# A change to a kernel

A Trainium2 kernel in raw Bass for eight cores. Each change is traced through the code before it is run; then its result is given, and at the end why.

## The inputs

From the reference program:

~~~python
kernel_name = 'mk_conv_seq_d2_conv_nhwc256_r4_4aea4e'
~~~

The reference program's inputs, by name, type and shape, before any split over the cores:

~~~text
x: float32 [32, 56, 56, 64]
L0_conv_kernel: float32 [3, 3, 64]
L1_conv_afno_w1: float32 [2, 16, 4, 32]
L1_conv_afno_b1: float32 [2, 16, 32]
L1_conv_afno_w2: float32 [2, 16, 32, 4]
L1_conv_afno_b2: float32 [2, 16, 4]
L1_conv_wq: float32 [64, 64]
L1_conv_bq: float32 [64]
L1_conv_wk: float32 [64, 64]
L1_conv_bk: float32 [64]
L1_conv_wv: float32 [64, 64]
L1_conv_bv: float32 [64]
L1_conv_lnk_g: float32 [8, 8]
L1_conv_lnk_b: float32 [8, 8]
L1_conv_lnv_g: float32 [8, 8]
L1_conv_lnv_b: float32 [8, 8]
L1_conv_wo: float32 [64, 64]
L1_conv_bo: float32 [64]
L1_conv_w_up: float32 [512, 64]
L1_conv_b_up: float32 [512]
L1_conv_w_down: float32 [64, 512]
L1_conv_b_down: float32 [64]
L1_conv_n1_g: float32 [64]
L1_conv_n1_b: float32 [64]
L1_conv_n2_g: float32 [64]
L1_conv_n2_b: float32 [64]
L1_conv_n3_g: float32 [64]
L1_conv_n3_b: float32 [64]
~~~

## The kernel

This version passes the check below. Parts that the changes do not touch are left out, as marked.

~~~python
from contextlib import ExitStack
import numpy as np
# ... lines 3 to 9 stand in the diff
B, H, W, C = 32, 56, 56, 64
CORES = 8
BC = B // CORES
PAIRS = BC // 2
TOK = H * W
KW = W // 2 + 1
FREQ = KW * H
NB, EXP, HEADS = 16, 8, 8
BS, DH = C // NB, C // HEADS
HID = BS * EXP
RELU_DVE = [(1, 3, 5, 7)] * 8
FF = C * EXP
EPS, LAM = 1e-5, 0.01
P = 128
BANK = 512
T2 = 2 * W
NT = H // 2
CH = 8 * W
NCH = TOK // CH
QUARTERS = [(0, 7), (7, 7), (14, 7), (21, 8)]
KW_JOBS = [j for k, n in QUARTERS for j in ((k, 4), (k + 4, n - 4))]
assert sum(n for _, n in QUARTERS) == KW
STEPS = [(n, b) for n in range(len(QUARTERS)) for b in range(2)]
HC = 2 * NB * HID // P
ROW_TILES = P // 32
CHUNK_OF = [2 * (j % ROW_TILES) + j // ROW_TILES for j in range(HC)]
ST_BANKS = [(len(STEPS) * HC + g) % 6 for g in range(6)] + [6, 7]
UC = FF // P
KV_JOBS = NT // 2
KV_AHEAD, KV_LAG = 6, 6
# ... lines 40 to 51 stand in the diff
VALUES_DVE = tuple(range(0, KV_JOBS, 3)) + (KV_JOBS - 1,)
NEXT_TAPS = (1, 2, 2, 2, 1, 0, 0)
ZW = KW * 2
DW = 2 * ZW
KP = (KW + 1) // 2
HS = 64
TAPS = [(dy, dx) for dy in range(3) for dx in range(3) if (dy, dx) != (1, 1)]
def constants():
    def angle(a, b, n):
        return 2 * np.pi * ((np.outer(a, b)) % n) / n
    k_w, k_h, pos = np.arange(KW), np.arange(H), np.arange(W)
# ... lines 63 to 82 left out
    sign = np.tile([[1.0], [-1.0]], (C, 1))
    same_image = np.kron(np.eye(2), np.ones((C, C)))
    centre = np.eye(P) - same_image / C
    same_head = np.kron(np.eye(P // DH), np.ones((DH, DH)))
    def sum_to_first(n):
        rest, first = np.eye(n), np.zeros((n, n))
        rest[0, 1:], rest[0, 0], first[:, 0] = -1, 0, 1
        return rest, first
    head_rest, head_first = (np.kron(np.eye(P // DH), m) for m in sum_to_first(DH))
    image_rest, image_first = (np.kron(np.eye(2), m) for m in sum_to_first(C))
# ... lines 93 to 99 left out
def laid_out(w):
    f = np.float32
    out = {}
    def pair_col(v):
        return np.tile(np.asarray(v).reshape(C), 2).reshape(P, 1)
    def pair_diag(m):
        z = np.zeros((P, P), f)
        z[:C, :C] = m
        z[C:, C:] = m
# ... lines 109 to 113 left out
    l1 = np.zeros((C, 2, 2, 2, 2, HID), f)
    l2 = np.zeros((2, 2, HID, HC, 2, 16), f)
    for n in range(NB):
        c, blk = n // 2, n % 2
        rows = slice(n * BS, (n + 1) * BS)
        cols = slice(n * BS - (c // 2) * 16, (n + 1) * BS - (c // 2) * 16)
# ... lines 120 to 135 left out
    for n in ("lnk_g", "lnk_b"):
        out["r_" + n] = np.broadcast_to(np.tile(np.asarray(w["L1_conv_" + n]).reshape(C), 2), (P, P))
    w_up, w_down = np.asarray(w["L1_conv_w_up"]), np.asarray(w["L1_conv_w_down"])
    out["w_up"] = np.tile(w_up.T, (2, 1))
    out["b_up"] = np.asarray(w["L1_conv_b_up"]).reshape(UC, P).T
    out["w_down"] = w_down.T.reshape(UC, P, C).transpose(1, 0, 2).reshape(P, UC * C)
    out["w_n3_b0"] = np.concatenate([np.asarray(w["L1_conv_n3_b"]), np.zeros(C, f)]).reshape(P, 1)
    return {n: np.ascontiguousarray(v, dtype=f) for n, v in out.items()}
GROUPS = {
    "first": ("k_eye", "k_eye32", "w_conv", "w_cols", "k_centre", "k_dft_w"),
# ... lines 146 to 150 left out
def packed(arrays):
    joined, places = {}, {}
    for group, names in GROUPS.items():
        at, parts = 0, []
        for n in names:
            a = arrays[n]
            parts.append(np.concatenate([a, np.zeros((P - a.shape[0], a.shape[1]), a.dtype)]))
            places[n] = (group, at, a.shape)
            at += a.shape[1]
# ... lines 160 to 162 left out
def build(nc, x, out, groups, places):
    ctx = ExitStack()
    with ctx:
        def sb(name, shape, dt=F32):
            return ctx.enter_context(nc.sbuf_tensor(name, shape, dt))
        stored = ctx.enter_context(nc.semaphore("stored"))
        sems = []
        def sem(name):
            s = ctx.enter_context(nc.semaphore(name))
            sems.append(s)
            return s
        big = sb("big", [P, 2 * 2 * UC * CH])
        used = groups["prep"].shape[1]
        group_sb = {"first": sb("first_w", list(groups["first"].shape)), "kept": sb("kept_w", list(groups["kept"].shape)),
                    "prep": big[:, 0:used]}
        wt = {n: group_sb[group][0:shape[0], at:at + shape[1]] for n, (group, at, shape) in places.items()}
        eye = wt["k_eye"]
        v_fix, v_first, wo_c, rest_g, k_sel, v_sel, o_sel = (big[:, used + n * P:used + (n + 1) * P] for n in range(7))
        kv_c = big[:, used + 7 * P:used + 9 * P]
        l1_w = sb("l1_w", [P, 2 * P])
        up_w = sb("up_w", [P, FF])
        col = {n: wt["w_cols"][:, i:i + 1] for i, n in enumerate(
            ["n1_g", "n1_b", "n2_g", "n2_b", "n3_g", "n3_b", "bq", "bk", "bv", "bo", "lnv_g", "lnv_b", "b_down"])}
        kv_w = sb("kv_w", [P, 2 * P])
        wo_v, wq_g, gc = sb("wo_v", [P, P]), sb("wq_g", [P, P]), sb("gc", [P, P])
        cb0, qb = sb("cb0", [P, 1]), sb("qb", [P, 1])
        y_b = sb("y_b", [P, 1])
        kvb_col = sb("kvb_col", [P, 2])
        up_b = sb("up_b", [P, UC])
        shrink_lo, over_b = sb("shrink_lo", [P, 1]), sb("over_b", [P, 1])
        dc_b, dc_s = sb("dc_b", [P, 1]), sb("dc_s", [P, 1])
        xin = sb("xin", [P, TOK])
        x1 = sb("x1", [P, TOK])
        flat = sb("flat", [P, H * ZW])
        zw = flat[:, :].rearrange("p (k h r) -> p k h r", h=H, r=2)
        x3 = flat[:, 0:TOK]
        tk = sb("tk", [P, 2 * KP * P])
        tk_tile = tk[:, :].rearrange("p (t c) -> p t c", c=P)
        tk_part = tk[:, :].rearrange("p (k r c) -> p k r c", k=KP, c=P)
        parts = sb("parts", [P, 4 * FREQ])
        f_sb = parts[:, 0:2 * FREQ]
        f_mov = parts[:, 2 * FREQ:4 * FREQ].rearrange("p (b f) -> p b f", f=FREQ)
        ostage = sb("ostage", [P, TOK])
        diag = ostage[:, 0:(len(TAPS) + 1) * 32]
        u_sb = sb("u_sb", [P, U_SLOTS, CH])
# ... lines 208 to 213 stand in the diff
            "p (n c) -> p n c", c=BANK)
        vhat = sb("vhat", [P, 3, 2, P])
        khat = sb("khat", [P, 3, 2, P + 2])
        sx = sb("sx", [P, 2 * KW * HS])
        spec = sx[:, :].rearrange("p (b k h) -> p b k h", b=2, h=HS)
        vw = sx[:, 0:2 * FREQ].rearrange("p (h k r) -> p h k r", h=H, r=2)
        sq = sb("sq", [P, 2, BANK])
        over = sq
        ln_sum, ln_std, ln_rstd = (sb("ln_" + n, [P, NT * 2]) for n in ("sum", "std", "rstd"))
# ... lines 223 to 229 stand in the diff
        ps = ctx.enter_context(nc.psum_tensor("ps", [P, 8, BANK], F32))
        first_in, mid_in, top_in, low_in, prep_in, kept_in, x1_in = (
            sem(n) for n in ("first_in", "mid_in", "top_in", "low_in", "prep_in", "kept_in", "x1_in"))
        diag_out, conv_mm, conv_act, tap_out, conv_pool = (
            sem(n) for n in ("diag_out", "conv_mm", "conv_act", "tap_out", "conv_pool"))
        eps_set, w_mm, w_act, w_sel, w_sign, w_fold_mm = (
            sem(n) for n in ("eps_set", "w_mm", "w_act", "w_sel", "w_sign", "w_fold_mm"))
        ones_out = sem("ones_out")
        x_in, conv_done = sem("x_in"), sem("conv_done")
        ln1_mm, ln1_out, ln1_sq, ln1_sum, ln1_std, ln1_rstd, x_norm = (
            sem(n) for n in ("ln1_mm", "ln1_out", "ln1_sq", "ln1_sum", "ln1_std", "ln1_rstd", "x_norm"))
        dw_mm, dw_out, dc_in, zw_ready, zt_mm, zt_act, zt_dve, dh_mm, f_act, f_dve = (
            sem(n) for n in ("dw_mm", "dw_out", "dc_in", "zw_ready", "zt_mm", "zt_act", "zt_dve", "dh_mm", "f_act", "f_dve"))
        v_dve, v_pool = sem("v_dve"), sem("v_pool")
        m_in = [sem(f"m_in{n}") for n in range(len(QUARTERS))]
        l1_mm, relu_act, relu_dve, l2_mm, over_out, spec_out = (
            sem(n) for n in ("l1_mm", "relu_act", "relu_dve", "l2_mm", "over_out", "spec_out"))
        st_mm, st_act, st_dve, ih_mm, v_out, vt_mm, vt_act, vt_dve, iw_mm, x2_out = (
            sem(n) for n in ("st_mm", "st_act", "st_dve", "ih_mm", "v_out", "vt_mm", "vt_act", "vt_dve", "iw_mm", "x2_out"))
        ln2_mm, ln2_sq, ln2_sum, ln2_std, ln2_rstd, ln2_out, x3_mm, x3_out = (
            sem(n) for n in ("ln2_mm", "ln2_sq", "ln2_sum", "ln2_std", "ln2_rstd", "ln2_out", "x3_mm", "x3_out"))
        kv_mm, kc_out, kv_sqd, kv_summed, kv_stdd, kv_rstdd, k_hat, kv_acc = (
# ... lines 252 to 259 stand in the diff
        assert len(all_sems) == len(sems)
        def bank(b, n, parts=P):
            return ps[0:parts, b, 0:n]
        def quarter(n):
            k, m = QUARTERS[n]
            return slice(k * H, (k + m) * H)
        def st_pairs(g):
            return range(2 * g, min(2 * g + 2, KP))
        def moved(b, ri, cols):
            return f_mov[ri:P:2, b, cols], f_sb[b * C:(b + 1) * C, ri * FREQ + cols.start:ri * FREQ + cols.stop]
        def frequencies(g):
            first, n = KW_JOBS[g]
            return (f_sb.rearrange("p (r k h) -> p k r h", r=2, h=H)[:, first:first + n],
                    bank(g, n * T2).rearrange("p (k r h) -> p k r h", r=2, h=H))
        def wait_values(eng, t):
            on_dve = sum(job <= t for job in VALUES_DVE)
# ... lines 276 to 279 left out
        def norm_values(eng, t, done):
            src, by = head_tiles(t, 1)
            eng.tensor_tensor(vhat[0:T2, t % 3, :, :].rearrange("p s (h d) -> p s h d", d=DH)[:, :, :, 1:],
                              src[:, :, :, 1:], by.broadcast_to([T2, 2, P // DH, DH - 1]), ALU.mult)\
               .then_inc(done, 1)
# ... lines 285 to 299 left out
        def wait_hid_slot(eng, step, half):
            if step >= 2:
                eng.wait_ge(l2_mm, 2 * (step - 2) + half + 1)
        def wait_relu(eng, job):
            step, c = divmod(job, HC)
# ... lines 305 to 307 left out
            else:
                eng.wait_ge(relu_act, job + 1 - on_dve)
        def wait_u(eng, c):
            if c < U_ACT:
                eng.wait_ge(u_act, c + 1)
            else:
                eng.wait_ge(u_dve, c + 1 - U_ACT)
        def wait_u_slot(eng, c):
            if c >= U_SLOTS:
                eng.wait_ge(up_mm, 2 * UC * (c - U_SLOTS + 1))
                eng.wait_ge(res_out, c - U_SLOTS + 1)
        def wait_shared(eng, even, odd, job):
            if job % 2 == 0:
                eng.wait_ge(even, job // 2 + 1)
            else:
                eng.wait_ge(odd, job // 2 + 1)
# ... lines 324 to 329 left out
        def taps_from(row):
            all_pixels = TAPS.index((0, 1) if row else (2, 1))
            return [all_pixels] + [t for t in range(len(TAPS)) if t != all_pixels]
        def tap_regions(i, row, n):
            (r0, r1, c0, c1), src = tap_area(taps_from(row)[i], row, n)
            to, image = (a[:, :].rearrange("p (h w) -> p h w", w=W)[:, r0:r1, c0:c1] for a in (x1, xin))
            assert i or (r0, r1, c0, c1) == (row, row + n, 0, W)
            return to, to if i else image, src
# ... lines 338 to 343 left out
        def conv_tap(dve, i, row, n):
            to, before, src = tap_regions(i, row, n)
            dve.scalar_tensor_tensor(to, src, tap_weight(i, row), before, ALU.mult, ALU.add).then_inc(conv_done, 1)
        def squares_sum(dve, g, squares, summed):
            dve.tensor_reduce(ln_sum[0:T2, g * 8:(g + 1) * 8], squares.rearrange("p (n c) -> p n c", c=C), AX_X, ALU.add)\
               .then_inc(summed, 1)
        def deviations(act, first, last, done):
            at = slice(first * 8, last * 8)
            act.activation(ln_std[0:T2, at], ln_sum[0:T2, at], ACT.Sqrt, bias=eps[0:T2, :]).then_inc(done, 1)
        def inverses(dve, first, last, done):
            at = slice(first * 8, last * 8)
            dve.reciprocal(ln_rstd[0:T2, at], ln_std[0:T2, at]).then_inc(done, 1)
# ... lines 356 to 369 left out
        def ln1_square(act, g):
# ... lines 371 to 373 left out
            act.activation(sq[0:T2, g % 2, :], bank(NEXT_BANKS[g % 2], BANK, T2), ACT.Square, scale=C ** -0.5)\
                .then_inc(ln1_sq, 1)
        def ln1_squares_sum(dve, g):
            dve.wait_ge(ln1_sq, g + 1)
            dve.tensor_copy(tk[0:T2, g * BANK:(g + 1) * BANK], bank(NEXT_BANKS[g % 2], BANK, T2)).then_inc(ln1_out, 1)
            squares_sum(dve, g, sq[0:T2, g % 2, :], ln1_sum)
        def ln1_norm(dve, g):
            tiles = tk[0:T2, g * BANK:(g + 1) * BANK].rearrange("p (n c) -> p n c", c=C)
            dve.wait_ge(ln1_out, g + 1)
            dve.tensor_tensor(tiles, tiles, ln_rstd[0:T2, g * 8:(g + 1) * 8].unsqueeze(2).broadcast_to([T2, 8, C]),
                              ALU.mult).then_inc(x_norm, 1)
# ... lines 385 to 393 left out
        def row_transform_copy(act, g):
            act.wait_ge(dw_mm, g + 1)
            act.activation(zw[:, :, 8 * g:8 * g + 8, :].rearrange("p k h r -> p h k r"),
                           bank(DW_BANKS[g % 5], 4 * DW).rearrange("p (h k r) -> p h k r", h=8, r=2), ACT.Copy,
                           scale=col["n1_g"]).then_inc(dw_out, 1)
# ... lines 399 to 401 left out
        POOL_ROWS = (48, 8)
# ... lines 403 to 416 left out
        with nc.Block() as block:
            @block.sync
            def _(sp):
                sp.dma_start(group_sb["first"][:, :], groups["first"]).then_inc(first_in, 16)
                for row, n, arrived in X_PARTS:
                    at = slice(row * W, (row + n) * W)
                    sp.dma_start(xin[:, at], x[0, :, at]).then_inc(arrived, 16)
# ... lines 424 to 430 left out
            def _(pool):
                pool.memset(eps[:, :], EPS).then_inc(eps_set, 1)
# ... lines 433 to 439 left out
                for t in range(len(TAPS)):
# ... lines 441 to 443 left out
                    to, before, _ = tap_regions(t, *POOL_ROWS)
                    pool.tensor_tensor(to, before, tap_product(t, *POOL_ROWS, product_place(t)), ALU.add).then_inc(conv_pool, 1)
# ... lines 446 to 451 left out
            def _(pe):
                def conv_taps():
                    for t in range(-1, len(TAPS)):
                        for c in range(4):
# ... lines 456 to 462 left out
                            for r in range(4):
                                lanes = slice(32 * r, 32 * r + 32)
                                to = ps[32 * c:32 * c + 32, r, 0:CH].rearrange("p (h w) -> p h w", w=W)[:, r0:r1, c0:c1]
# ... lines 466 to 495 left out
                def folded_weights():
                    pe.wait_ge(w_sel, 2)
                    pe.wait_ge(dw_out, LN1_BANKS.index(FOLD_BANK) + 1)
# ... lines 499 to 523 left out
            def _(act):
                act.wait_ge(eps_set, 1)
                act.activation(ln_std[:, 0:1], eps[:, :], ACT.Sqrt)
                def conv_copy(r):
                    act.wait_ge(conv_mm, 1)
                    act.activation(conv_place(r), bank(r, CH), ACT.Copy).then_inc(conv_act, 1)
# ... lines 530 to 538 left out
                def spectrum_copy(i):
                    act.wait_ge(dw_mm, i + 1)
                    h = 8 * LN1_ORDER[i]
                    act.activation(zw[:, :, h:h + 8, :].rearrange("p k h r -> p h k r"),
                                   bank(LN1_BANKS[i], 4 * DW).rearrange("p (h k r) -> p h k r", h=8, r=2), ACT.Copy,
                                   scale=col["n1_g"]).then_inc(dw_out, 1)
# ... lines 545 to 588 left out
                for t in range(len(TAPS)):
                    _, _, src = tap_regions(t, *POOL_ROWS)
                    act.activation(tap_product(t, *POOL_ROWS, product_place(t)), src, ACT.Copy,
                                   scale=tap_weight(t, POOL_ROWS[0])).then_inc(tap_out, 1)
# ... lines 593 to 624 left out
            def _(dve):
# ... lines 626 to 639 left out
                dve.tensor_tensor(diag[:, 32:].rearrange("p (t c) -> p t c", c=32),
                                  wt["k_eye32"].unsqueeze(1).broadcast_to([P, len(TAPS), 32]),
                                  wt["w_conv"].unsqueeze(2).broadcast_to([P, len(TAPS), 32]), ALU.mult).then_inc(diag_out, 1)
# ... lines 643 to 665 left out
        for pair in range(PAIRS):
            final = pair == PAIRS - 1
            with nc.Block() as block:
                @block.sync
                def _(sp):
# ... lines 671 to 678 left out
                    for c, n in STORES:
                        at = slice(c * CH, (c + n) * CH)
                        sp.wait_ge(o_out, c + n)
                        sp.dma_start(out[pair, :, at], ostage[:, at]).then_inc(stored, 16)
                @block.tensor
                def _(pe):
# ... lines 685 to 694 left out
                    def layer1(step, sub):
# ... lines 696 to 699 left out
                        for g in range(ROW_TILES):
                            job = step * HC + sub * ROW_TILES + g
                            if job < 6:
                                wait_shared(pe, f_act, f_dve, job)
                            else:
                                wait_relu(pe, job - 6)
# ... lines 706 to 708 left out
                    def layer2(step, half):
# ... lines 710 to 714 left out
                        for last in (2, 3):
                            wait_relu(pe, step * HC + half * ROW_TILES + last)
                        for q in range(ROW_TILES):
                            j = half * ROW_TILES + q
                            c = CHUNK_OF[j]
                            mm = pe.matmul(ps[32 * q:32 * q + 32, 6 + step % 2, 0:cols],
                                           wt["w_l2"][:, c * 32:(c + 1) * 32], f_hid[:, step % 2, j, 0:cols],
                                           start=(half == 0), stop=(half == 1))
                        mm.then_inc(l2_mm, 1)
                    def spectrum_transposes(g):
                        if g < 6:
                            job = len(STEPS) * HC - 6 + g
                            wait_relu(pe, job)
                            last = min(max(2 * k + 1 for k in st_pairs(g)), KW - 1)
                            pe.wait_ge(spec_out, max(i + 1 for i, (n, _) in enumerate(STEPS) if QUARTERS[n][0] <= last))
                        else:
                            pe.wait_ge(spec_out, len(STEPS))
                        for k in st_pairs(g):
                            n = pair_rows(k)
                            for b in range(2):
                                o, at = ((k % 2) * 2 + b) * P, (b * KW + 2 * k) * HS
                                mm = pe.transpose(ps[0:n, ST_BANKS[g], o:o + P], sx[:, at:at + n], eye[:, :])
# ... lines 737 to 750 left out
                    for part in range(4):
                        wait_shared(pe, st_act, st_dve, 2 * part)
                        wait_shared(pe, st_act, st_dve, 2 * part + 1)
                        last = [ks[-1] for _, ks, _ in inverse_banks(part)]
                        for i in range(4):
                            for ri, name in enumerate(("k_idft_re", "k_idft_im")):
                                for odd in range(2):
                                    k = 8 * part + 2 * i + odd
                                    if k < KW:
                                        rows = slice(odd * HS, odd * HS + H)
# ... lines 761 to 763 left out
                                        if ri == 1 and k in last:
                                            mm.then_inc(ih_mm, 1)
                    pe.wait_ge(v_out, 8)
                    for g in range(NT // 4):
# ... lines 768 to 771 left out
                    def kv(t):
                        pe.wait_ge(x3_out, min(t + 1, NCH))
                        if t >= 6:
                            pe.wait_ge(kc_out, t - 5)
                        for s in range(2):
                            at = (2 * t + s) * T2
                            mm = pe.matmul(ps[0:T2, t % 6, s * 2 * P:(s + 1) * 2 * P], x3[:, at:at + T2],
                                           kv_w[:, :], start=True, stop=True)
                        mm.then_inc(kv_mm, 1)
                    def keep_busy(n):
                        for _ in range(n):
                            pe.matmul(bank(7, 2 * P), wt["k_centre"][:, :], wt["w_down"][:, 0:2 * P], start=True, stop=True)
                    def kv_products(t):
                        pe.wait_ge(k_hat, t + 1)
                        wait_values(pe, t)
                        for s in range(2):
                            mm = pe.matmul(bank(6, P + 2), vhat[0:T2, t % 3, s, :], khat[0:T2, t % 3, s, :],
                                           start=(t == 0 and s == 0), stop=(t == KV_JOBS - 1 and s == 1))
                        mm.then_inc(kv_acc, 1)
                    for t in range(NT // 4 + 5):
                        if t < NT // 4:
# ... lines 793 to 797 left out
                        if 2 <= t < NT // 4 + 2:
                            g = t - 2
                            pe.wait_ge(x2_out, g + 1)
                            for s in range(4):
                                at = (4 * g + s) * T2
                                mm = pe.matmul(ps[0:T2, g, s * P:(s + 1) * P], x1[:, at:at + T2],
# ... lines 804 to 815 left out
                    for t in range(KV_AHEAD, KV_JOBS + KV_LAG):
                        if t < KV_JOBS:
                            kv(t)
                        if t >= KV_LAG:
                            kv_products(t - KV_LAG)
                        if t >= KV_JOBS:
                            keep_busy(1)
                    keep_busy(1)
                    pe.wait_ge(kvt_ready, 1)
                    pe.matmul(bank(0, P), kvt[:, :], wo_v[:, :], start=True, stop=True).then_inc(t1_mm, 1)
                    keep_busy(1)
                    pe.wait_ge(t1_out, 1)
# ... lines 828 to 834 stand in the diff
                            mm = pe.transpose(ps[:, XT_BANK, s * T2:(s + 1) * T2], tk_tile[0:T2, 4 * c + s, :],
                                              eye[0:T2, 0:T2])
                        mm.then_inc(ut_mm, 1)
                    pe.wait_ge(mix_ready, 1)
                    for g in range(NT // 4):
                        for s in range(4):
# ... lines 841 to 856 stand in the diff
                                wait_u(pe, c)
                            rows = slice(b * C, (b + 1) * C)
                            pe.matmul(bank(UP_BANKS[job], CH), up_w[rows, u * P:(u + 1) * P], u_sb[rows, c % U_SLOTS, :],
                                      start=True, stop=True).then_inc(up_mm, 1)
                    def down(c, u):
                        pe.wait_ge(gelu_out, 2 * UC * c + 2 * u + 2)
                        if u == 0 and DOWN_BANKS[c] == XT_BANK:
                            wait_u(pe, NCH - 1)
# ... lines 865 to 871 stand in the diff
                            mm = pe.matmul(ps[b * C:(b + 1) * C, DOWN_BANKS[c], 0:CH],
                                           wt["w_down"][:, u * C:(u + 1) * C], m_hid[:, c % 2, 2 * u + b, :],
# ... lines 874 to 880 stand in the diff
                                up(c, (2 * u, 2 * u + 1))
                            if half == 0 and c + 1 < NCH:
                                u_transposes(c + 1)
                            if (c, half) == (LN1_FROM, 0) and not final:
                                pe.wait_ge(ln3_out, NT // 4)
# ... lines 886 to 892 stand in the diff
                        down(NCH - 1, u)
                    if not final:
                        pe.wait_ge(gelu_out, NCH * 2 * UC)
                        pe.wait_ge(o_out, LN1_FROM)
                        for g in range(NT // 4):
                            row_transform(pe, g)
                @block.scalar
                def _(act):
                    for g in range(0, 8, 2):
                        first, n = KW_JOBS[g]
                        act.wait_ge(zt_mm, g + 1)
                        act.activation(tk_tile[0:T2, first:first + n, :],
                                       bank(g, n * P, T2).rearrange("p (k c) -> p k c", c=P), ACT.Copy).then_inc(zt_act, 1)
                    for g in range(0, 8, 2):
# ... lines 907 to 909 left out
                        act.activation(*frequencies(g), ACT.Copy).then_inc(f_act, 1)
                    def hidden(step, half):
                        cols = QUARTERS[STEPS[step][0]][1] * H
                        wait_hid_slot(act, step, half)
                        for c in range(half * ROW_TILES, (half + 1) * ROW_TILES):
                            if c not in RELU_DVE[step]:
                                job = step * HC + c
                                act.wait_ge(l1_mm, job + 1)
                                act.activation(f_hid[:, step % 2, c, 0:cols], bank(job % 6, cols), ACT.Relu,
                                               bias=wt["b_l1"][:, CHUNK_OF[c]:CHUNK_OF[c] + 1]).then_inc(relu_act, 1)
                    def above(step):
# ... lines 921 to 924 left out
                        act.activation(over[:, step % 2, 0:cols], bank(6 + step % 2, cols), ACT.Relu,
                                       bias=over_b[:, :]).then_inc(over_out, 1)
                    def spectrum_copies(g):
                        act.wait_ge(st_mm, g + 1)
                        for k in st_pairs(g):
                            cp = act.activation(*st_copy(k), ACT.Copy)
# ... lines 931 to 940 left out
                    for g in range(0, NT // 4, 2):
                        act.wait_ge(vt_mm, g + 1)
                        act.activation(tk[0:DW, g * BANK:(g + 1) * BANK], bank(g, BANK, DW), ACT.Copy).then_inc(vt_act, 1)
                    def kv_square(t):
# ... lines 945 to 947 left out
                        act.activation(kv_sq[0:T2, t % 4, :], bank(t % 6, BANK, T2), ACT.Square, scale=DH ** -0.5)\
                            .then_inc(kv_sqd, 1)
                    def kv_copy(t):
# ... lines 951 to 953 left out
                        act.activation(kc[0:T2, t % 6, :], bank(t % 6, BANK, T2), ACT.Copy).then_inc(kc_out, 1)
                    def kv_deviation(t):
# ... lines 956 to 958 left out
                        act.activation(kv_std[0:T2, t % 2, :], kv_sum[0:T2, t % 2, :], ACT.Sqrt, bias=eps[0:T2, :])\
                            .then_inc(kv_stdd, 1)
                    for t in range(NT // 4 + 3):
                        if t < NT // 4:
# ... lines 963 to 965 left out
                            act.activation(sq[0:T2, t % 2, :], bank(t, BANK, T2), ACT.Square, scale=C ** -0.5).then_inc(ln2_sq, 1)
                        if 1 <= t <= NT // 4:
                            act.wait_ge(ln2_sum, t)
                            deviations(act, t - 1, t, ln2_std)
                        if t >= 3:
                            g = t - 3
                            act.wait_ge(x3_mm, g + 1)
                            act.activation(x3[:, g * CH:(g + 1) * CH], bank(g, CH), ACT.Copy).then_inc(x3_out, 1)
                        if t >= 6:
                            kv_square(t - 6)
                            kv_copy(t - 6)
                        if t >= 8:
                            kv_deviation(t - 8)
                    for t in range(2, KV_JOBS):
                        if t + 2 < KV_JOBS:
                            kv_square(t + 2)
                        kv_deviation(t)
                        if t + 2 < KV_JOBS:
# ... lines 984 to 1005 stand in the diff
                            job = c * 2 * UC + j
# ... lines 1007 to 1014 stand in the diff
                    if not final:
                        act.wait_ge(ln1_sum, NT // 4)
                        deviations(act, 0, NT // 4, ln1_std)
                        for g in range(NT // 4):
                            row_transform_copy(act, g)
                @block.vector
                def _(dve):
                    for g in range(1, 8, 2):
                        first, n = KW_JOBS[g]
                        dve.wait_ge(zt_mm, g + 1)
                        dve.tensor_copy(tk_tile[0:T2, first:first + n, :],
                                        bank(g, n * P, T2).rearrange("p (k c) -> p k c", c=P)).then_inc(zt_dve, 1)
                    dve.wait_ge(dh_mm, 1)
                    dve.tensor_scalar(ps[:, 0, 0:1], ps[:, 0, 0:1], dc_s[:, :], None, ALU.add).then_inc(dc_in, 1)
# ... lines 1029 to 1032 left out
                    dve.tensor_scalar(zw[:, 0, :, 0], zw[:, 0, :, 0], dc_b[:, :], None, ALU.add).then_inc(zw_ready, 1)
                    def hidden(step, half):
                        cols = QUARTERS[STEPS[step][0]][1] * H
                        wait_hid_slot(dve, step, half)
                        for c in range(half * ROW_TILES, (half + 1) * ROW_TILES):
                            if c in RELU_DVE[step]:
                                job = step * HC + c
                                dve.wait_ge(l1_mm, job + 1)
                                dve.tensor_scalar(f_hid[:, step % 2, c, 0:cols], bank(job % 6, cols),
                                                  wt["b_l1"][:, CHUNK_OF[c]:CHUNK_OF[c] + 1], 0.0, ALU.add, ALU.max)\
                                   .then_inc(relu_dve, 1)
                    def shrink(step):
                        n, b = STEPS[step]
                        first, count = QUARTERS[n]
                        src, above = (a.rearrange("p (k h) -> p k h", h=H) for a in (
                            bank(6 + step % 2, count * H), over[:, step % 2, 0:count * H]))
                        dve.wait_ge(over_out, step + 1)
                        dve.scalar_tensor_tensor(spec[:, b, first:first + count, 0:H], src, shrink_lo[:, :], above,
# ... lines 1051 to 1066 left out
                    for part in range(4):
                        for i, (_, ks, held) in enumerate(inverse_banks(part)):
                            at = slice(ks[0], ks[-1] + 1, 2)
                            rows = vw[:, :, at, :].rearrange("p h k r -> p k h r")
                            dve.wait_ge(ih_mm, 2 * part + i + 1)
                            dve.tensor_tensor(rows, bank(held, len(ks) * T2).rearrange("p (k h r) -> p k h r", h=H, r=2),
                                              zw[:, at, :, :], ALU.add).then_inc(v_out, 1)
                    for g in range(1, NT // 4, 2):
                        dve.wait_ge(vt_mm, g + 1)
                        dve.tensor_copy(tk[0:DW, g * BANK:(g + 1) * BANK], bank(g, BANK, DW)).then_inc(vt_dve, 1)
                    def kv_squares_sum(t):
# ... lines 1078 to 1080 left out
                        dve.tensor_reduce(kv_sum[0:T2, t % 2, :],
                                          kv_sq[0:T2, t % 4, :].rearrange("p (n c) -> p n c", c=DH), AX_X, ALU.add)\
# ... lines 1083 to 1095 left out
                    for t in range(NT // 4 + 3):
                        if t < NT // 4:
                            at = slice(t * CH, (t + 1) * CH)
                            dve.wait_ge(iw_mm, t + 1)
                            dve.tensor_tensor(x1[:, at], bank(t, CH), x1[:, at], ALU.add).then_inc(x2_out, 1)
                        if 2 <= t < NT // 4 + 2:
                            a = t - 2
                            dve.wait_ge(ln2_sq, a + 1)
                            squares_sum(dve, a, sq[0:T2, a % 2, :], ln2_sum)
                        if t >= 3:
                            g = t - 3
                            dve.wait_ge(ln2_std, g + 1)
                            inverses(dve, g, g + 1, ln2_rstd)
                            dve.wait_ge(ln2_rstd, g + 1)
                            dve.tensor_tensor(
                                tk[0:T2, g * BANK:(g + 1) * BANK].rearrange("p (n c) -> p n c", c=C)[:, :, 1:],
                                bank(g, BANK, T2).rearrange("p (n c) -> p n c", c=C)[:, :, 1:],
                                ln_rstd[0:T2, g * 8:(g + 1) * 8].unsqueeze(2).broadcast_to([T2, 8, C - 1]), ALU.mult)\
# ... lines 1114 to 1121 left out
                        if t >= 2 and t - 2 in VALUES_DVE:
                            values(t - 2)
                    dve.wait_ge(kv_acc, KV_JOBS)
                    dve.tensor_tensor(kv_masked[:, :], bank(6, P), gk[:, :], ALU.mult).then_inc(kv_chain, 1)
                    dve.wait_ge(kv_chain, 1)
                    dve.scalar_tensor_tensor(kvt[:, :], bk[:, :], ps[:, 6, P:P + 1], kv_masked[:, :],
                                             ALU.mult, ALU.add).then_inc(kvt_ready, 1)
                    dve.wait_ge(t1_mm, 1)
                    dve.tensor_copy(t1[:, :], bank(0, P)).then_inc(t1_out, 1)
                    dve.wait_ge(mix_mm, 1)
# ... lines 1132 to 1145 stand in the diff
                        dve.wait_ge(ut_mm, c + 1)
                        wait_u_slot(dve, c)
                        dve.tensor_copy(u_sb[:, c % U_SLOTS, :], bank(XT_BANK, CH)).then_inc(u_dve, 1)
                    def output(c):
                        at = slice(c * CH, (c + 1) * CH)
# ... lines 1151 to 1165 stand in the diff
                                if t == 0:
                                    dve.wait_ge(x_in, 16)
                                    dve.wait_ge(ln2_mm, NT // 4)
                                else:
                                    dve.wait_ge(conv_done, t)
                                conv_tap(dve, t, 0, 8 * NEXT_DVE)
                            taps_done += NEXT_TAPS[c]
                        if c >= 1 and (final or c < LN1_FROM):
                            output(c - 1)
                        if not final:
                            for u in range(UC):
                                if c >= LN1_FROM and u == UC - 1:
                                    output(c - 1)
                                if (c - LN1_FROM) * UC + u in range(NT // 4):
                                    ln1_squares_sum(dve, (c - LN1_FROM) * UC + u)
                    if not final:
                        dve.wait_ge(ln1_std, 1)
                        inverses(dve, 0, NT // 4, ln1_rstd)
                        dve.wait_ge(ln1_rstd, 1)
                        for g in range(NT // 4):
                            ln1_norm(dve, g)
                    output(NCH - 1)
                @block.gpsimd
                def _(pool):
                    for t in range(NT // 4):
                        pool.wait_ge(iw_mm, t + 1)
                        pool.memset(tk[0:T2, t * BANK:(t + 1) * BANK].rearrange("p (n c) -> p n c", c=C)[:, :, 0:1], 1.0)\
                            .then_inc(ones_out, 1)
                    for t in range(KV_JOBS):
# ... lines 1195 to 1199 left out
                        pool.tensor_tensor(khat[0:T2, t % 3, :, 0:P].rearrange("p s (h d) -> p s h d", d=DH), src,
                                           by.broadcast_to([T2, 2, P // DH, DH]), ALU.mult).then_inc(k_hat, 1)
                        if t not in VALUES_DVE:
                            norm_values(pool, t, v_pool)
                    def residual(c):
# ... lines 1205 to 1207 left out
                        pool.tensor_scalar(ostage[:, c * CH:(c + 1) * CH], u_sb[:, c % U_SLOTS, :], col["n3_g"], y_b[:, :],
                                           ALU.mult, ALU.add).then_inc(res_out, 1)
                    if final:
                        for c in range(NCH):
                            residual(c)
                    else:
                        rows = (8 * NEXT_DVE, H - 8 * NEXT_DVE)
                        pool.wait_ge(x_in, 16)
                        pool.wait_ge(ln2_mm, NT // 4)
                        for t in range(len(TAPS)):
                            if t >= 3:
                                residual(t - 3)
                            to, before, src = tap_regions(t, *rows)
# ... lines 1221 to 1223 left out
                            pool.tensor_scalar(product, src, tap_weight(t, rows[0]), None, ALU.mult).then_inc(tap_out, 1)
                            pool.wait_ge(tap_out, t + 1)
                            pool.tensor_tensor(to, before, product, ALU.add).then_inc(conv_pool, 1)
                        for c in range(len(TAPS) - 3, NCH):
# ... lines 1228 to 1233 left out
def kernel(**inputs):
# ... lines 1235 to 1237 left out
    images = np.asarray(inputs["x"]).reshape(CORES, PAIRS, 2, TOK, C).transpose(0, 1, 2, 4, 3)
# ... lines 1239 to 1246 left out
    result = np.stack([r.results[core]["out_0_dram"] for core in range(CORES)]).reshape(B, C, TOK)
    return np.ascontiguousarray(result.transpose(0, 2, 1)).reshape(B, H, W, C)
~~~

## The check

Each version is built for the chip and then run in the instruction-level simulator with its race detector on. The run must end, and the outputs must be finite and agree with the reference within bounds. A version can fail by a data race, a semaphore race, a deadlock, NaN or inf, wrong values, a read of memory that it has not written, or a refusal by the build. The simulator fills memory that was never written with NaN and refuses most reads of bytes that still belong to an earlier tile.

## Change 1, to the kernel above

~~~diff
--- before.py
+++ after.py
@@ -3,7 +3,7 @@
 import concourse.bass as bass
 import concourse.mybir as mybir
 F32 = mybir.dt.float32
-F32R = mybir.dt.float32r
+I32 = mybir.dt.int32
 ALU = mybir.AluOpType
 ACT = mybir.ActivationFunctionType
 AX_X = mybir.AxisListType.X
@@ -40,12 +40,13 @@
 LN1_FROM = NCH - 2
 XT_BANK = 0
 DOWN_BANKS = (7, 6, 7, 6, 7, 0, 1)
-UP_FIRST = [7, 2, 1, 3, 4, 2, 1, 3]
-UP_LAST = [2, 3, 4, 7]
-UP_BANKS = UP_FIRST + [1 + (job + 3) % 4 for job in range(len(UP_FIRST), NCH * 2 * UC - len(UP_LAST))] + UP_LAST
+UP_FIRST = [1, 2, 3, 4, 5, 6, 1, 2]
+UP_LAST = [3, 4, 7, 2]
+UP_BANKS = UP_FIRST + [1 + (job + 2) % 4 for job in range(len(UP_FIRST), NCH * 2 * UC - len(UP_LAST))] + UP_LAST
 U_SLOTS = 3
-U_ACT = 2
-LN3_ORDER = (0, 2, 1, 3, 4, 5, 6)
+U_ACT = 1
+LN3_BATCHES = ((0, 2), (2, 7))
+NEWTON_STEPS = 3
 NEXT_BANKS = (5, 6)
 NEXT_DVE = NCH - 2
 STORES = ((0, 3), (3, 2), (5, 1), (6, 1))
@@ -208,6 +209,7 @@
         big = big[:, :].rearrange("p (n u t) -> p n u t", n=2, t=CH)
         f_hid = big
         m_hid = big
+        x4_sq = big[:, 1, :, :].rearrange("p u t -> p (u t)").rearrange("p (g c) -> p g c", c=BANK)
         kc = big[:, 0, 0:7, :].rearrange("p a b -> p (a b)")[:, 0:6 * BANK].rearrange(
             "p (n c) -> p n c", c=BANK)
         kv_sq = big[:, 1, 0:5, :].rearrange("p a b -> p (a b)")[:, 0:4 * BANK].rearrange(
@@ -223,7 +225,8 @@
         kv_sum, kv_std = (sb("kv_" + n, [P, 2, BANK // DH]) for n in ("sum", "std"))
         tap_p = sb("tap_p", [P, (NCH - NEXT_DVE) * CH])
         kv_rstd = sb("kv_rstd", [P, 4, BANK // DH])
-        eps = sb("eps", [P, 1])
+        eps, gelu_ready = sb("eps", [P, 1]), sb("gelu_ready", [P, 1])
+        ln_half, ln_prod = sb("ln_half", [P, NT * 2]), sb("ln_prod", [P, NT * 2])
         kv_masked, kvt = sb("kv_masked", [P, P]), sb("kvt", [P, P])
         t1 = sb("t1", [P, P])
         mix = sb("mix", [P, P])
@@ -252,8 +255,8 @@
             sem(n) for n in ("kv_mm", "kc_out", "kv_sqd", "kv_summed", "kv_stdd", "kv_rstdd", "k_hat", "kv_acc"))
         kvt_ready, kv_chain, t1_mm, t1_out, mix_mm, mix_ready = (
             sem(n) for n in ("kvt_ready", "kv_chain", "t1_mm", "t1_out", "mix_mm", "mix_ready"))
-        x4_mm, ln3_sq, ln3_sum, ln3_std, ln3_rstd, ln3_out = (
-            sem(n) for n in ("x4_mm", "ln3_sq", "ln3_sum", "ln3_std", "ln3_rstd", "ln3_out"))
+        x4_mm, x4_kept, ln3_sq, ln3_sum, ln3_guess, ln3_rstd, ln3_out = (
+            sem(n) for n in ("x4_mm", "x4_kept", "ln3_sq", "ln3_sum", "ln3_guess", "ln3_rstd", "ln3_out"))
         ut_mm, u_act, u_dve, up_mm, gelu_out, down_mm, res_out, o_out = (
             sem(n) for n in ("ut_mm", "u_act", "u_dve", "up_mm", "gelu_out", "down_mm", "res_out", "o_out"))
         all_sems = range(sems[0].num, sems[-1].num + 1)
@@ -828,7 +831,7 @@
                     pe.matmul(bank(1, P), wq_g[:, :], t1[:, :], start=True, stop=True).then_inc(mix_mm, 1)
                     keep_busy(1)
                     def u_transposes(c):
-                        pe.wait_ge(ln3_out, LN3_ORDER.index(c) + 1)
+                        pe.wait_ge(ln3_out, c + 1)
                         if c >= 1:
                             wait_u(pe, c - 1)
                         for s in range(4):
@@ -841,16 +844,14 @@
                             mm = pe.matmul(ps[0:T2, g, s * P:(s + 1) * P], x3[:, (4 * g + s) * T2:(4 * g + s + 1) * T2], mix[:, :],
                                            start=True, stop=True)
                         mm.then_inc(x4_mm, 1)
-                        if g == 4:
-                            u_transposes(0)
-                    keep_busy(3)
+                    u_transposes(0)
                     def up(c, jobs):
                         for j in jobs:
                             job, (u, b) = c * 2 * UC + j, divmod(j, 2)
                             if UP_BANKS[job] in UP_BANKS[:job]:
                                 pe.wait_ge(gelu_out, job - UP_BANKS[:job][::-1].index(UP_BANKS[job]))
                             elif UP_BANKS[job] < NT // 4:
-                                pe.wait_ge(ln3_out, LN3_ORDER.index(UP_BANKS[job]) + 1)
+                                pe.wait_ge(x4_kept, UP_BANKS[job])
                             if job >= len(UP_BANKS) - len(UP_LAST) and UP_BANKS[job] in DOWN_BANKS:
                                 pe.wait_ge(o_out, 5)
                             if j == 0:
@@ -865,7 +866,8 @@
                         elif u == 0 and c == NCH - 1:
                             pe.wait_ge(gelu_out, len(UP_BANKS) - UP_BANKS[::-1].index(DOWN_BANKS[c]))
                         elif u == 0:
-                            pe.wait_ge(gelu_out, len(UP_FIRST) - UP_FIRST[::-1].index(7))
+                            if DOWN_BANKS[c] in UP_FIRST:
+                                pe.wait_ge(gelu_out, len(UP_FIRST) - UP_FIRST[::-1].index(DOWN_BANKS[c]))
                             if c >= 2:
                                 pe.wait_ge(o_out, c - 1)
                         for b in range(2):
@@ -874,7 +876,16 @@
                                            start=(u == 0), stop=(u == UC - 1))
                         if u == UC - 1:
                             mm.then_inc(down_mm, 1)
-                    for c in range(NCH):
+                    up(0, range(4))
+                    u_transposes(1)
+                    up(0, range(4, 8))
+                    for half in range(2):
+                        for u in (2 * half, 2 * half + 1):
+                            down(0, u)
+                        up(1, range(4 * half, 4 * half + 4))
+                        if half == 0:
+                            u_transposes(2)
+                    for c in range(2, NCH):
                         for half in range(2):
                             us = (2 * half, 2 * half + 1)
                             for u in us:
@@ -886,7 +897,7 @@
                             for u in us:
                                 if (c - LN1_FROM) * UC + u in range(NT // 4) and not final:
                                     ln1_product(pe, (c - LN1_FROM) * UC + u)
-                            if c >= 1:
+                            if c >= 2:
                                 for u in us:
                                     down(c - 1, u)
                     for u in range(UC):
@@ -984,22 +995,23 @@
                             kv_copy(t + 2)
                     def ln3_square(g):
                         act.wait_ge(x4_mm, g + 1)
-                        if g >= 2:
-                            act.wait_ge(ln3_sum, g - 1)
-                        act.activation(sq[0:T2, g % 2, :], bank(g, BANK, T2), ACT.Square, scale=C ** -0.5).then_inc(ln3_sq, 1)
+                        act.activation(x4_sq[0:T2, g, :], bank(g, BANK, T2), ACT.Square, scale=C ** -0.5).then_inc(ln3_sq, 1)
+                    def x4_copy(g):
+                        act.activation(tk[0:T2, g * BANK:(g + 1) * BANK], bank(g, BANK, T2), ACT.Copy).then_inc(x4_kept, 1)
                     def u_copy(c):
                         act.wait_ge(ut_mm, c + 1)
                         wait_u_slot(act, c)
                         act.activation(u_sb[:, c % U_SLOTS, :], bank(XT_BANK, CH), ACT.Copy).then_inc(u_act, 1)
-                    for g in range(NT // 4 + 1):
-                        if g < NT // 4:
-                            ln3_square(g)
+                    act.activation(gelu_ready[:, :], eps[:, :], ACT.Gelu)
+                    for g in range(NT // 4):
+                        ln3_square(g)
+                        if g == NT // 4 - 1:
+                            u_copy(0)
                         if g >= 1:
-                            act.wait_ge(ln3_sum, g)
-                            deviations(act, g - 1, g, ln3_std)
-                        if g == 4:
-                            u_copy(0)
+                            x4_copy(g)
                     for c in range(NCH):
+                        if c == 1:
+                            act.wait_ge(ln3_sum, NT // 4)
                         if c >= 2:
                             act.wait_ge(down_mm, c - 1)
                         for j in range(2 * UC):
@@ -1007,8 +1019,6 @@
                             act.wait_ge(up_mm, job + 1)
                             act.activation(m_hid[:, c % 2, j, :], bank(UP_BANKS[job], CH), ACT.Gelu,
                                            bias=up_b[:, j // 2:j // 2 + 1]).then_inc(gelu_out, 1)
-                            if j == 3 and c + 1 < U_ACT:
-                                u_copy(c + 1)
                             g = (c - LN1_FROM) * UC + (j - 3) // 2
                             if not final and j % 2 == 1 and 0 <= g < NT // 4:
                                 ln1_square(act, g)
@@ -1132,14 +1142,33 @@
                     dve.tensor_tensor(mix[:, :], bank(1, P), gc[:, :], ALU.add).then_inc(mix_ready, 1)
                     def ln3_squares_sum(g):
                         dve.wait_ge(ln3_sq, g + 1)
-                        squares_sum(dve, g, sq[0:T2, g % 2, :], ln3_sum)
+                        squares_sum(dve, g, x4_sq[0:T2, g, :], ln3_sum)
+                    def ln3_inverses(batch):
+                        first, last = LN3_BATCHES[batch]
+                        at = slice(first * 8, last * 8)
+                        half, y, prod = (a[0:T2, at] for a in (ln_half, ln_rstd, ln_prod))
+                        guesses = batch * (2 + 3 * NEWTON_STEPS - 1)
+                        dve.wait_ge(ln3_sum, last)
+                        dve.tensor_scalar(half, ln_sum[0:T2, at], EPS, -0.5, ALU.add, ALU.mult).then_inc(ln3_guess, 1)
+                        dve.wait_ge(ln3_guess, guesses + 1)
+                        dve.tensor_scalar(y.bitcast(I32), half.bitcast(I32), -0.5, float(0x5f3759df - 0x40400000),
+                                          ALU.mult, ALU.add).then_inc(ln3_guess, 1)
+                        for step in range(NEWTON_STEPS):
+                            done = guesses + 2 + 3 * step
+                            dve.wait_ge(ln3_guess, done)
+                            dve.tensor_tensor(prod, half, y, ALU.mult).then_inc(ln3_guess, 1)
+                            dve.wait_ge(ln3_guess, done + 1)
+                            dve.tensor_tensor(prod, prod, y, ALU.mult).then_inc(ln3_guess, 1)
+                            dve.wait_ge(ln3_guess, done + 2)
+                            dve.scalar_tensor_tensor(y, prod, 1.5, y, ALU.add, ALU.mult)\
+                               .then_inc(ln3_guess if step < NEWTON_STEPS - 1 else ln3_rstd, 1)
                     def ln3_norm(g):
-                        dve.wait_ge(ln3_std, g + 1)
-                        inverses(dve, g, g + 1, ln3_rstd)
-                        dve.wait_ge(ln3_rstd, LN3_ORDER.index(g) + 1)
+                        to = tk[0:T2, g * BANK:(g + 1) * BANK].rearrange("p (n c) -> p n c", c=C)
+                        dve.wait_ge(ln3_rstd, 1 if g < LN3_BATCHES[0][1] else 2)
+                        if g >= 1:
+                            dve.wait_ge(x4_kept, g)
                         dve.tensor_tensor(
-                            tk[0:T2, g * BANK:(g + 1) * BANK].rearrange("p (n c) -> p n c", c=C),
-                            bank(g, BANK, T2).rearrange("p (n c) -> p n c", c=C),
+                            to, to if g >= 1 else bank(g, BANK, T2).rearrange("p (n c) -> p n c", c=C),
                             ln_rstd[0:T2, g * 8:(g + 1) * 8].unsqueeze(2).broadcast_to([T2, 8, C]), ALU.mult)\
                            .then_inc(ln3_out, 1)
                     def u_copy(c):
@@ -1151,15 +1180,20 @@
                         dve.wait_ge(down_mm, c + 1)
                         dve.wait_ge(res_out, c + 1)
                         dve.tensor_tensor(ostage[:, at], bank(DOWN_BANKS[c], CH), ostage[:, at], ALU.add).then_inc(o_out, 1)
-                    for g in range(NT // 4):
+                    for g in range(*LN3_BATCHES[0]):
                         ln3_squares_sum(g)
-                        if g == 1:
-                            ln3_norm(0)
-                    for g in LN3_ORDER[1:]:
+                    ln3_inverses(0)
+                    for g in range(*LN3_BATCHES[0]):
+                        ln3_norm(g)
+                    for g in range(*LN3_BATCHES[1]):
+                        ln3_squares_sum(g)
+                    u_copy(1)
+                    ln3_inverses(1)
+                    for g in range(*LN3_BATCHES[1]):
                         ln3_norm(g)
                     taps_done = 0
                     for c in range(NCH):
-                        if U_ACT <= c + 1 < NCH:
+                        if U_ACT < c + 1 < NCH:
                             u_copy(c + 1)
                         if not final:
                             for t in range(taps_done, taps_done + NEXT_TAPS[c]):
~~~

### Trace

**Step 1. The hunks in order.**
- `F32R` goes and `I32` arrives.
- `UP_FIRST`, `UP_LAST` and `UP_BANKS` change. `U_ACT` goes from 2 to 1. `LN3_ORDER` is replaced by `LN3_BATCHES`, and `NEWTON_STEPS = 3` is new.
- `x4_sq` is a new view of `big[:, 1]`.
- New SBUF tensors: `gelu_ready`, `ln_half`, `ln_prod`.
- Semaphores: `ln3_std` goes; `x4_kept` and `ln3_guess` arrive.
- PE: `u_transposes` counts in order, `keep_busy(3)` goes, `up` waits on `x4_kept`, the `down` bank guard becomes conditional, and chunks 0 and 1 are hand-scheduled.
- ACT: squares go to `x4_sq`, banks 1 to 6 are copied to `tk`, a Gelu is preloaded, and a `ln3_sum` wait appears at c = 1.
- DVE: the inverse root is computed by Newton steps, the norm runs in place in `tk`, and `u_copy(1)` is early.

**Step 2. Names and space.** No printed line uses `F32R` or `LN3_ORDER` after the edit; left-out lines cannot be checked. Growth is 4 + 224 + 224 = 452 bytes per partition, and the weight widths are hidden, so no sum is formed. Semaphores rise by one from roughly a hundred, against the 256 on the core, of which some are reserved.

**Step 3. `x4_sq` shape and overlap.** `big[:, 1]` has 8·448 = 3584 elements, which is 7·512, so seven groups fit exactly. Earlier tenants are `f_hid` and `kv_sq`. Does ACT overwrite `kv_sq` while DVE still reads it? `ln3_square` waits on `x4_mm`, which follows `mix_ready`, `t1_out`, `kvt_ready` and `kv_acc`. The last needs every `k_hat`, hence every kv sum. The next tenant is `m_hid[:, 1]` at c = 1. It is written after `act.wait_ge(ln3_sum, NT // 4)`, and all seven sums have then read their squares. Chunk 0 uses `big[:, 0]`, disjoint from the squares.

**Step 4. Semaphore arithmetic of `ln3_inverses`.** Batch 0: half gives 1, the guess gives 2. Step 0 waits 2, 3, 4 and gives 3, 4, 5. Step 1 gives 6, 7, 8. Step 2 waits 8, gives 9, waits 9, gives 10, waits 10, and its last write increments `ln3_rstd` to 1. Batch 1 has `guesses` = 2 + 9 − 1 = 10 and waits 11 first, as needed. Each same-engine read-after-write has its wait, which the Trainium skill's VectorE page requires because the DRAIN gives no visibility.

**Step 5. Are the numbers right?** With v = variance + EPS, `half` = −v/2. Its bits as int32 are −2^31 + bits(v) − 0x00800000. Times −0.5 this is 0x40400000 − bits(v)/2. Adding 0x5f3759df − 0x40400000 leaves 0x5f3759df − bits(v)/2, the classic guess. The VectorE page says integers are converted to fp32 and exact only below 2^24, so values near 2^31 lose at most about a hundred units in the bit pattern, a relative error near 1e-5. The result stays below 2^31. Newton: `prod` = −v·y²/2, then y = (prod + 1.5)·y. Three steps take about 3% to below 1e-6. The squares carry scale C^-0.5, so the sum is already the mean. All operands start at partition 0 in SBUF, so no quadrant hazard exists.

**Step 6. ACT loop against PE and DVE.** ACT issues sq 0, sq 1, copy 1, up to sq 5, copy 5, sq 6, `u_copy(0)`, copy 6, then the gelus. `u_copy(0)` needs `ut_mm` 1, which needs `ln3_out` 1. `ln3_norm(0)` needs `ln3_rstd` 1, thus sums 0 and 1, thus `ln3_sq` 2. Nothing there needs copy 6. PE reaches `u_transposes(0)` after all x4 matmuls, which need only `mix_ready`. No cycle is present.

**Step 7. Bank 0.** Readers are `ln3_square(0)` on ACT and `ln3_norm(0)` on DVE. The norm follows the square through `ln3_sum`, so the two never meet. The transposes wait for `ln3_out` 1. `u_transposes(1)` waits `u_act` 1, and `u_transposes(2)` waits `u_dve` 1.

**Step 8. The rest of `tk`.** Copy g follows `x4_mm`. `ln3_norm(g)` waits `x4_kept` ≥ g, and copy g makes the count g. Old `tk` readers in the x3 phase completed before `x3_out`. Transposes 1 to 6 read groups after `ln3_out` c + 1, matching the norm order 0, 1, 2 to 6.

**Step 9. Up banks, first trips.** Jobs 0–3 use banks 1, 2, 3, 4 with `x4_kept` 1–4; jobs 4 and 5 use 5 and 6 with `x4_kept` 5 and 6. Those counts cover both ACT reads; DVE no longer reads these banks. Job 6 on bank 1 waits gelu 1, job 7 on bank 2 waits 2. Job 8 is bank 3 (gelu 3), job 9 bank 4 (gelu 4), job 10 bank 1 (gelu 7), job 11 bank 2 (gelu 8). Between `up(0, range(4))` and the next four, `u_transposes(1)` needs `ln3_out` 2; norm 1 needs `x4_kept` 1. Consecutive up jobs with different row halves use different banks, and reuse is separated by a gelu wait.

**Step 10. Last trips.** Jobs 48 to 55 take 3, 4, 1, 2, 3, 4, 7, 2. Job 54 has bank 7, absent from earlier up banks, so the first two conditions add nothing. Is bank 7 still being read by `output(4)`? Job 54 meets `pe.wait_ge(o_out, 5)`, which closes it. `output(4)` runs on DVE at c = 5, after at most ln1 sums 0–2, which need ACT only up to job 47. Job 55 on bank 2 waits gelu 52.

**Step 11. Down banks.** c = 0 on bank 7 has only earlier PE `keep_busy` writes behind it. c = 1 on bank 6 waits gelu 6, which is job 5's read. c = 2 and 4 wait `o_out` 1 and 3. c = 3 waits `o_out` 2. c = 5 waits for the last u copy. c = 6 on bank 1 waits gelu 51, and the last bank-1 job is 50.

**Step 12. The DVE order.** `u_copy(1)` precedes `ln3_inverses(1)`. It needs `ut_mm` 2, whose PE predecessors are up jobs 0–3 (`x4_kept` 4) and `ln3_out` 2, all earlier than it. ACT at c = 1 waits for `ln3_sum` 7, issued before `u_copy(1)`. `u_transposes(2)` needs `ln3_out` 3 after batch 1; PE has given everything that requires. The main loop copies chunks 2 to 6, since `U_ACT < c + 1`, so `u_dve` ends at 6 and `wait_u(6)` asks for 6. At c = 2 ACT needs `down_mm` 1, which PE completes before up(2) on gelus 0–7.

**Step 13. Reused statistics.** `ln_sum` is overwritten by ln1 sums long after `half` was waited on. `ln_rstd` is rewritten after `ln3_norm` completes through `ln3_out`. `gelu_ready` is written only by ACT and read by nobody; `eps` was set in the prologue. The guards inside `ln1_product` are left out and unchanged, and the order of those calls from c = 5 is unchanged.

**Step 14. Weighing.** No fault was found. The riskiest new access is ACT's gelu write of `m_hid[:, 1]` over `x4_sq`, closed by `act.wait_ge(ln3_sum, NT // 4)`. Next is job 54 on bank 7, closed by the `o_out` 5 wait. Residual doubt lies in the int32 bitcast arithmetic as the builder accepts it, and in hidden uses of removed names. The forecast is that this version passes.

Verdict before the run: it passes the check (chance of passing: 86 in 100).

### Result

The version passed the check.

## Why change 1 passed

A near version deadlocked:

~~~text
DeadlockException: Deadlock detected!
simulate(): machine quiescent with 9 timeline(s) still parked — deadlock:
  Core 0: ACT waits for PE, PE waits for ACT.
  Core 0: ACT is stuck at I-2070 (Activation, kernel.py:1020): up_mm (Sem193) is 54 and must be >= 55. PE I-1558 (Matmult, kernel.py:860) would add 1, but comes 1 instruction after I-1557, where PE is stuck; 57 more instructions would add to it.
  Core 0: PE is stuck at I-1557 (EventSemaphore, just before kernel.py:860): x4_kept (Sem184) is 6 and must be >= 7. ACT I-4028 (Activation, kernel.py:1000) would add 1, but comes 200 instructions after I-2070, where ACT is stuck; 5 more instructions would add to it.
[cut]
~~~

From that version to this one:

~~~diff
--- before.py
+++ after.py
@@ -851,5 +851,5 @@
                             if UP_BANKS[job] in UP_BANKS[:job]:
                                 pe.wait_ge(gelu_out, job - UP_BANKS[:job][::-1].index(UP_BANKS[job]))
-                            else:
+                            elif UP_BANKS[job] < NT // 4:
                                 pe.wait_ge(x4_kept, UP_BANKS[job])
                             if job >= len(UP_BANKS) - len(UP_LAST) and UP_BANKS[job] in DOWN_BANKS:
~~~

The easiest place to break was job 54. `UP_LAST = [3, 4, 7, 2]` gives it bank 7, which no earlier up job uses, so the reuse branch does not apply. The fallback wait on `x4_kept` fits only banks that held an x4 group and were copied. ACT copies groups 1 to 6, so the count reaches 6 per pair.

The near version had a bare `else:` and asked for 7. Its message shows this: PE stuck with `x4_kept` 6, needing 7; ACT stuck at the Gelu that needs `up_mm` 55, the wait for job 54. The next `x4_kept` increment comes 200 instructions behind ACT's stall and five more follow it. That makes six, one pair's worth of copies, so they are likely the next pair's. The deciding rule comes from the code, and the message confirms it: a wait must not exceed what can be added before it.

`elif UP_BANKS[job] < NT // 4:` tests 7 < 7 and issues no such wait. Bank 7 is still protected: job 54 is at least 52 and 7 is in `DOWN_BANKS`, so `pe.wait_ge(o_out, 5)` follows. `output(4)`, the last reader of bank 7 before it, gives that count. In the non-final pair it sits behind ln1 sums 0 to 2, which need ACT only through job 47, so no new cycle forms.

The trace in hindsight. The forecast was right. Step 10 decided it: job 54 takes bank 7, neither of the first two conditions adds a wait, and `o_out` 5 orders the write. Recounting gives the same values, including gelu 52 for job 55 and job 50 as the last on bank 1. Step 2 left the space sum open and step 13 rested on `ln1_product`, whose waits are left out. The result settles that the build accepts the int32 bitcast arithmetic, that space suffices and that hidden lines use no removed name; it settles them for the builder and simulator only, and a chip run is not run.

To carry over. When a bank schedule moves a bank's first use to a late job, evaluate the first-use wait for that bank and compare its count with the increments that can precede it. Then find the separate wait that orders the bank's previous reader.
